# A change to a kernel

A Trainium2 kernel in raw Bass. Each change is traced through the code before it is run; then its result is given, and at the end why.

## The inputs

From the reference program:

~~~python
kernel_name = 'mk_conv_preact_d4_conv_nchw64_r2_c9aec5'
~~~

The reference program's inputs, by name, type and shape:

~~~text
x: float32 [4, 32, 96, 96]
L0_conv_w_qkv: float32 [96, 32]
L0_conv_rel_h: float32 [1, 14, 1, 4]
L0_conv_rel_w: float32 [1, 1, 14, 4]
L1_conv_W_ih: float32 [512, 32]
L1_conv_W_hh: float32 [512, 128]
L1_conv_b_ih: float32 [512]
L1_conv_b_hh: float32 [512]
L1_conv_W_lin: float32 [32, 128]
L1_conv_b_lin: float32 [32]
L2_conv_p_w: float32 [18, 32, 3, 3]
L2_conv_p_b: float32 [18]
L2_conv_m_w: float32 [9, 32, 3, 3]
L2_conv_m_b: float32 [9]
L2_conv_conv_w: float32 [32, 32, 3, 3]
L3_conv_M: float32 [8, 8]
~~~

## The kernel

This version passes the check below. Parts that the changes do not touch are left out, as marked.

~~~python
from contextlib import ExitStack
import concourse.bass as bass
from concourse import mybir
F32 = mybir.dt.float32
BF16 = mybir.dt.bfloat16
I32 = mybir.dt.int32
U32 = mybir.dt.uint32
ALU = mybir.AluOpType
ACT = mybir.ActivationFunctionType
AX = mybir.AxisListType
P = 128
B, C, H, W = 4, 32, 96, 96
HALO = 3
XROWS = HALO + H + 21
GN_EPS = 1e-5
XPARTS = 3
STATS = 24
def instance_stats(eng, x_rows, stats, mean_var, sem, loaded):
    flat = x_rows.rearrange("p h w -> p (h w)")
    n = H * W // 512
    for i in range(n):
        if i % (n // len(loaded)) == 0:
            eng.wait_ge(loaded[i // (n // len(loaded))], 16)
        eng.bn_stats(stats[:, 6 * i:6 * i + 6], flat[:, 512 * i:512 * (i + 1)]).then_inc(sem, 1)
    eng.wait_ge(sem, n)
    eng.bn_aggr(mean_var, stats[:, 0:6 * n]).then_inc(sem, 1)
    return n + 1
def known_stats(eng, pieces, mean_var, sem):
    eng.bn_aggr(mean_var, pieces[:, :]).then_inc(sem, 1)
    return 1
def is_first(i):
    return isinstance(i, int) and i == 0
def wait_apart(eng, sem, value, passed):
    eng.wait_ge(sem, value)
    eng.sem_inc(passed, 1)
BLOCK = 8
WIN = BLOCK + 2 * HALO
HEADS = 4
D = C // HEADS
NB = 6
KEYS = WIN * WIN
HKEYS = KEYS // 2
QS = BLOCK * BLOCK
NHB = H // BLOCK
SCOLS = NB * BLOCK + 2 * HALO
NTERM = 6
ROWS = NTERM * 2 * D
NFILL = 6
MISC = 13
def halo_attention_layer(nc, x_in, x, w_q, w_k, w_v, rel, head_mask, head_rows, identity, k_parts, q_parts,
                         stats_out):
    ctx = ExitStack()
    with ctx:
        def sb(name, shape, dt=F32):
            return ctx.enter_context(nc.sbuf_tensor("l0_" + name, shape, dt))
        def sem(name):
            return ctx.enter_context(nc.semaphore("l0_" + name))
# ... lines 58 to 68 left out
        ident = sb("ident", [P, P])
# ... lines 70 to 84 left out
        def ps(name):
            return ctx.enter_context(nc.psum_tensor("l0_" + name, [P, 512], F32))
        s_ps = [ps(f"s{i}") for i in range(2)]
        st_ps = [ctx.enter_context(nc.psum_tensor(f"l0_st{i}", [P, 1024], F32)) for i in range(2)]
# ... lines 89 to 94 left out
        pool_passed = sem("pool_passed")
# ... lines 96 to 129 left out
        EARLY = 13
        LOADS = 2
        STORES = 6
        USES = ([("q", 0), ("k", 0), ("k", 1)], [("k", 2), ("o", 0)], [("o", 1), ("v", 0)], [("v", 1), ("v", 2)])
        K_TERMS = (slice(0, 3), slice(3, 5), slice(5, 6))
        Q_TERMS = (slice(0, 3), slice(3, 5), slice(5, 6))
        x_img = x[:, HALO:HALO + H, :]
        def use_number(G, b, s):
            order = [u for u in (0, 1, "max", 2) if u == "max" or u < len(USES[b])]
            return G * MISC + (EARLY + sum(1 + len(USES[a]) for a in range(b)) + order.index(s))
        def last_use(b, s):
            b, s = (b, s - 1) if s else ((b - 1) % B, 2)
            return (b, s, *USES[b][s]) if s < len(USES[b]) else None
        block = ctx.enter_context(nc.Block())
        @block.sync
        def _(sp):
# ... lines 146 to 156 left out
            def store_k(G, half, i):
                sp.wait_ge(k_split, 3 * G + i + 1)
                terms = K_TERMS[i]
                sp.dma_start(k_parts[half, :, terms, :],
                             kp[:, i].rearrange("p b n -> p (b n)").unsqueeze(1).to_broadcast(
                                 [P, terms.stop - terms.start, NB * KEYS])).then_inc(parts_stored, 16)
            def store_q(G, half):
                sp.wait_ge(q_split, G + 1)
                for terms in Q_TERMS:
                    sp.dma_start(q_parts[half, :, terms, :],
                                 qp[:, 0:terms.stop - terms.start].rearrange("p i b s q -> p i (b s q)")).then_inc(parts_stored, 16)
            def load_stacks(G, half, load, used):
                wait_apart(sp, parts_stored, 16 * STORES * (G + 1), sp_passed)
                if used is not None:
                    sp.wait_ge(st_done, used)
                rows = slice(P // 2 * load, P // 2 * (load + 1))
                for stacks, parts in ((kst[0:ROWS, half, load].rearrange("p b a k n -> p (b a) (k n)"), k_parts),
                                      (qst[0:ROWS, half, load].rearrange("p b a k s q -> p (b a) (k s q)"), q_parts)):
                    sp.dma_start(stacks, parts[half, rows].rearrange("(g r) t n -> (r t) g n", r=2 * D)).then_inc(
                        stacked[half][load], 16)
            def place_maxima(U, par, half, b):
                sp.wait_ge(m_split, 2 * U + 2)
                for i in range(2):
                    sp.dma_start(qst[ROWS + i:ROWS + i + 1, half, b // 2, b % 2],
                                 mparts[0:2 * NB, par, i, :]).then_inc(m_placed[b], 16)
# ... lines 182 to 190 left out
            with sp.Fori(0, NHB) as hb:
                for half in range(2):
                    G = hb * 2 + half
                    for b in range(B):
                        U = G * B + b
# ... lines 196 to 214 left out
        def _(pool):
# ... lines 216 to 226 left out
            def windows(G, half):
                wait_apart(pool, strip_ready, G + 1, pool_passed)
                for blk in range(NB):
                    ins = pool.tensor_copy(xwin[:, half, blk, :].rearrange("p (i j) -> p i j", j=WIN),
                                           strip[:, half, :, BLOCK * blk:BLOCK * blk + WIN])
                ins.then_inc(win_ready, 1)
            def splits(G):
                if not is_first(G):
                    pool.wait_ge(parts_stored, 16 * STORES * G)
                wait_apart(pool, k32_ready, 3 * G + 3, pool_passed)
                pool.tensor_copy(kp[:, 0], k32[:, :, :]).then_inc(k_split, 1)
                pool.wait_ge(q_part, 2 * G + 1)
# ... lines 239 to 251 left out
            def add_attention(hb, G, half, i):
                if i == 0:
                    pool.wait_ge(strip_ready, G + 4 - half)
                pool.wait_ge(recip_done, 2 * G + i + 3)
                pool.tensor_tensor(sums_in[:, i, 0, :], sums_in[:, i, 0, :], sums_in[:, i, 1, :], ALU.mult).then_inc(quot_done, 1)
                pool.wait_ge(quot_done, 2 * G + i + 1)
                rows = x_img[:, bass.ds(hb * BLOCK + i * (BLOCK // 2), BLOCK // 2), NB * BLOCK * half:NB * BLOCK * (half + 1)]
                pool.tensor_tensor(rows, sums_in[:, i, 0, :].rearrange("p (i c) -> p i c", i=BLOCK // 2), rows,
                                   ALU.add).then_inc(x_added, 1)
                pool.wait_ge(x_added, 2 * G + i + 4)
            def body(hb, first=False):
                for half in range(2):
                    G = hb * 2 + half
                    splits(G + 2)
                    if not (first and half == 0):
                        for i in range(2):
                            add_attention(hb - (1 - half), G - 1, 1 - half, i)
                    pool.wait_ge(misc_done, use_number(G, 3, 1) + 1)
                    windows(G + 3, 1 - half)
# ... lines 271 to 276 left out
        def _(act):
# ... lines 278 to 283 left out
            def part_k(G):
                act.wait_ge(k_rest, G + 1)
                act.activation(kp[:, 1], k32[:, :, :], ACT.Copy).then_inc(k_split, 1)
            def part_q(G, i):
                if i == 0:
                    if not is_first(G):
                        act.wait_ge(parts_stored, 16 * STORES * G)
                    act.wait_ge(q32_ready, 2 * G + 2)
                else:
                    act.wait_ge(q_rest, G + 1)
                act.activation(qp[:, i], q32[:, :, :, :], ACT.Copy).then_inc(q_part, 1)
            def read_q(G, n):
                act.wait_ge(misc_done, n + 1)
                if not is_first(G):
                    act.wait_ge(q_split, G)
                for slot in range(2):
                    ins = act.activation(q32[:, :, slot, :], misc_ps[:, 0:NB * QS].rearrange("p (k q) -> p k q", q=QS),
                                         ACT.Copy, scale=hmask[:, slot:slot + 1])
                    ins.then_inc(q32_ready, 1)
                act.wait_ge(q32_ready, 2 * G + 2)
                act.sem_inc(misc_read, 1)
            def read_v(G, half, i, n):
                act.wait_ge(misc_done, n + 1)
                act.wait_ge(fills_set, 4)
                if not isinstance(G, int):
                    act.wait_ge(pv_done, G * 12 - 11)
                act.activation(v[:, half, 4 * i:4 * i + 4, :, :, 0:D].rearrange("p t b h d -> p t (b h) d"),
                               misc_ps[0:HKEYS, :].rearrange("p (t m d) -> p t m d", t=4, d=D), ACT.Copy).then_inc(v_ready, 1)
                act.wait_ge(v_ready, 3 * G + i + 1)
                act.sem_inc(misc_read, 1)
            def read_o(G, i, n):
                act.wait_ge(misc_done, n + 1)
                act.wait_ge(x_added, 2 * G + 1)
                act.activation(sums_in[:, i].rearrange("p k n -> p (k n)"), misc_ps[:, 0:NB * QS], ACT.Copy).then_inc(sums_in_done, 1)
                act.wait_ge(sums_in_done, 2 * G + i + 1)
                act.sem_inc(misc_read, 1)
            def exps(st, slot):
                act.wait_ge(st_done, st + 2)
                act.wait_ge(pv_done, st)
                act.activation(pt[:, slot].rearrange("p k a c n -> p (k a c n)"), st_ps[slot][0:HKEYS, :], ACT.Exp).then_inc(exp_done, 1)
# ... lines 324 to 333 left out
            PART_AT = {(0, 2): ("q", 0), (2, 1): ("q", 1), (2, 2): ("k", 1)}
            with act.Fori(0, NHB) as hb:
                for half in range(2):
                    G = hb * 2 + half
# ... lines 338 to 354 left out
        def _(dve):
# ... lines 356 to 361 left out
            dve.scalar_tensor_tensor(out=shift[:, :], in0=mv[:, 0:1], scalar=-1.0, in1=rstd[:, :],
                                     op0=ALU.mult, op1=ALU.mult).then_inc(pads_mean, 1)
            dve.wait_ge(x_pads_zero, 2)
            for rows in (slice(0, HALO), slice(HALO + H, XROWS)):
                dve.tensor_scalar(x[:, rows, :], x[:, rows, :], 0.0, mv[:, 0:1], ALU.mult, ALU.add).then_inc(pads_mean, 1)
            dve.wait_ge(consts_in, 16 * 16)
            dve.sem_inc(s_read, 2)
# ... lines 369 to 371 left out
            def load(hb, half):
                to, of = (slice(HALO, SCOLS), slice(0, SCOLS - HALO)) if half == 0 else \
                         (slice(0, SCOLS - HALO), slice(W - (SCOLS - HALO), W))
                dve.tensor_scalar(strip[:, half, :, to], x[:, bass.ds(hb * BLOCK, WIN), of], rstd[:, 0:1], shift[:, 0:1],
                                  ALU.mult, ALU.add).then_inc(strip_ready, 1)
            def read_k(G, i, n):
                dve.wait_ge(misc_done, n + 1)
                if i == 0 and not is_first(G):
                    dve.wait_ge(k_split, 3 * G)
                dve.tensor_tensor(k32[:, 2 * i:2 * i + 2, :], misc_ps[:, 0:2 * KEYS].rearrange("p (k n) -> p k n", n=KEYS),
                                  relb[:, :, :].rearrange("p i j -> p (i j)").unsqueeze(1).to_broadcast([P, 2, KEYS]),
                                  ALU.add).then_inc(k32_ready, 1)
                dve.wait_ge(k32_ready, 3 * G + i + 1)
                dve.sem_inc(misc_read, 1)
            def row_stats(hb):
                dve.wait_ge(x_added, 4 * hb + 7)
                for i in range(2):
                    rows = x_img[:, bass.ds(hb * BLOCK + i * (BLOCK // 2), BLOCK // 2), :]
                    dve.bn_stats(stats_out[:, bass.ds((hb * 2 + i) * 6, 6)],
                                 rows.rearrange("p h w -> p (h w)")).then_inc(rows_counted, 1)
            def row_max(U, par, j):
                f = U * NFILL + j
                dve.wait_ge(s_filled, f + 1)
                dve.tensor_reduce(mx[:, par, j // 3, 2 * (j % 3):2 * (j % 3) + 2],
                                  s_ps[j % 2][:, 0:2 * KEYS].rearrange("p (k n) -> p k n", n=KEYS), AX.X, ALU.max).then_inc(s_read, 1)
            def split_max(U, par, n, b_last, placed):
                dve.wait_ge(misc_done, n + 1)
                if placed is not None:
                    dve.wait_ge(m_placed[b_last], placed)
                src = misc_ps[0:2 * NB, 0:P]
                dve.tensor_scalar(mparts[:, par, 0, :], src, -1.0, None, ALU.mult).then_inc(m_split, 1)
                dve.wait_ge(m_split, 2 * U + 1)
                dve.scalar_tensor_tensor(out=mparts[:, par, 1, :], in0=src, scalar=-1.0, in1=mparts[:, par, 0, :],
                                         op0=ALU.mult, op1=ALU.subtract).then_inc(m_split, 1)
                dve.wait_ge(m_split, 2 * U + 2)
                dve.sem_inc(misc_read, 1)
            def read_sums(G, U, half, b):
                dve.wait_ge(misc_done, G * MISC + EARLY)
                dve.wait_ge(pv_done, U * 3 + 4)
                dve.tensor_copy(osb[:, half, b, :].rearrange("p (i k j) -> p k i j", i=BLOCK, j=BLOCK),
                                pv_ps[:, 0:NB * QS].rearrange("p (k i j) -> p k i j", i=BLOCK, j=BLOCK)).then_inc(pv_read, 1)
            def invert_sums(G, i):
                dve.wait_ge(sums_in_done, 2 * G + i + 1)
                dve.reciprocal(sums_in[:, i, 1, :], sums_in[:, i, 1, :]).then_inc(recip_done, 1)
# ... lines 416 to 431 left out
            INVERT_AT = {(2, 0): 0, (3, 0): 1}
            def body(hb, first=False):
                for half in range(2):
                    G = hb * 2 + half
                    for b in range(B):
                        U = G * B + b
# ... lines 438 to 463 left out
        def _(pe):
# ... lines 465 to 469 left out
            def use(kind, half, i, n):
# ... lines 471 to 476 left out
                elif kind == "o":
                    N = BLOCK * NB * BLOCK // 2
# ... lines 479 to 487 left out
                else:
                    for blk in range(NB):
                        mm = pe.matmul(misc_ps[:, QS * blk:QS * (blk + 1)], wq[:, :],
                                       strip[:, half, HALO:HALO + BLOCK, HALO + BLOCK * blk:HALO + BLOCK * (blk + 1)],
                                       start=True, stop=True)
                mm.then_inc(misc_done, 1)
            def maxima(U, par, n):
                pe.wait_ge(misc_read, n + 1)
                pe.wait_ge(s_read, U * NFILL + NFILL + 2)
                pe.transpose(misc_ps[0:2 * NB, 0:P], mx[:, par].rearrange("p a k -> p (a k)"), ident[:, :]).then_inc(misc_done, 1)
            def fill(U, half, b, j, uses):
                if j == 0 and b % 2 == 0:
                    pe.wait_ge(stacked[half][b // 2], 16 * LOADS * uses)
                f = U * NFILL + j
                pe.wait_ge(s_read, f + 1)
                for k in range(2):
                    blk = 2 * (j % 3) + k
                    mm = pe.matmul(s_ps[j % 2][:, KEYS * k:KEYS * (k + 1)],
                                   qst[0:ROWS, half, b // 2, b % 2, j // 3, blk].rearrange("p s q -> p (s q)"),
                                   kst[0:ROWS, half, b // 2, b % 2, j // 3, blk, :], start=True, stop=True)
                mm.then_inc(s_filled, 1)
            def turned_scores(st, slot, half, b, s, placed):
                if placed is not None:
                    pe.wait_ge(m_placed[b], placed)
                pe.wait_ge(exp_done, st)
                for k in range(2):
                    blk = 2 * s + k
                    for pair in range(2):
                        for chunk in range(2):
                            at = 512 * k + P * (2 * pair + chunk)
                            mm = pe.matmul(st_ps[slot][0:HKEYS, at:at + P],
                                           kst[0:ROWS + 2, half, b // 2, b % 2, pair, blk, HKEYS * chunk:HKEYS * (chunk + 1)],
                                           qst[0:ROWS + 2, half, b // 2, b % 2, pair, blk].rearrange("p s q -> p (s q)"), start=True, stop=True)
                mm.then_inc(st_done, 1)
            def sums(G, U, half, b, s, slot):
                if s == 0:
# ... lines 524 to 526 left out
                for k in range(2):
                    blk = 2 * s + k
                    for chunk in range(2):
                        for h in range(HEADS):
                            mm = pe.matmul(pv_ps[32 * h:32 * h + 2 * D, QS * blk:QS * (blk + 1)],
                                           v[:, half, 2 * blk + chunk, b, h, :],
                                           pt[:, slot, k, h // 2, chunk, QS * (h % 2):QS * (h % 2 + 1)],
                                           start=(chunk == 0), stop=(chunk == 1))
                mm.then_inc(pv_done, 1)
            for half in range(2):
                pe.wait_ge(strip_ready, half + 1)
# ... lines 538 to 550 left out
            with pe.Fori(0, NHB) as hb:
                for half in range(2):
                    G = hb * 2 + half
                    for b in range(B):
                        U = G * B + b
# ... lines 556 to 583 left out
def lstm_layer(nc, x, w_ih_rep, w_hh_t, bias_ih, bias_hh, w_lin_t, b_lin_rep, stats_in, stats_out):
    HID = 128
    STEPS = 4
    CHUNKS = ((0, 8), (8, 24), (24, 48), (48, 72), (72, 96))
    CHUNK = max(b - a for a, b in CHUNKS)
    NCH = len(CHUNKS)
    ctx = ExitStack()
    with ctx:
        def sb(name, shape, dt=F32):
            return ctx.enter_context(nc.sbuf_tensor("l1_" + name, shape, dt))
        def sem(name):
            return ctx.enter_context(nc.semaphore("l1_" + name))
# ... lines 596 to 617 left out
        gates_ps = [ctx.enter_context(nc.psum_tensor(f"l1_g{i}", [P, 512], F32)) for i in range(6)]
        lin_ps = [ctx.enter_context(nc.psum_tensor(f"l1_l{i}", [P, 512], F32)) for i in range(2)]
# ... lines 620 to 640 left out
        SLICE = [0, 2, 1, 3]
        FUNC = [ACT.Sigmoid, ACT.Tanh, ACT.Sigmoid, ACT.Sigmoid]
        x_img = x[:, HALO:HALO + H, :]
        def gate_ps(c, g):
            return gates_ps[3 * c + max(g - 1, 0)][:, (g == 1) * 2 * H:((g == 1) + 1) * 2 * H]
# ... lines 646 to 651 left out
            def copied(k):
                sp.wait_ge(stacked[k], 16 * 16)
                sp.sem_inc(xs_ready, (CHUNKS[k][1] - CHUNKS[k][0]) // (2 * STEPS))
# ... lines 655 to 668 left out
            def then(ins):
                nonlocal n
                ins.then_inc(pool_step, 1)
                n += 1
                pool.wait_ge(pool_step, n)
# ... lines 674 to 712 left out
            def gates(i, c):
                for g in range(4):
                    act.wait_ge(gates_done[c], 4 * i + max(g + 1, 2))
                    if g == 0:
                        act.wait_ge(hid_done[c], i + 1)
                    act.activation(gate[:, c, g, :], gate_ps(c, g), FUNC[g],
                                   bias=bias[:, SLICE[g]:SLICE[g] + 1]).then_inc(gates_act[c], 1)
            def cells(i, c):
                act.wait_ge(cell_done[c], i + 1)
                act.activation(tcell[:, c, :], cell[:, c, :], ACT.Tanh).then_inc(tanh_done[c], 1)
# ... lines 723 to 728 left out
        def _(dve):
# ... lines 730 to 736 left out
            part0, part1, part2 = (part[:, 0, i, 0:CHUNKS[0][1]] for i in range(3))
            dve.tensor_scalar(y, xt[:, 0:CHUNKS[0][1], :], mv[:, 0:1], rstd[:, 0:1], ALU.subtract, ALU.mult).then_inc(dve_prep, 1)
            dve.wait_ge(part_cast, 1)
            dve.tensor_tensor(y, y, part0, ALU.subtract).then_inc(dve_prep, 1)
# ... lines 741 to 744 left out
            def cell_ops(i, c):
                dve.wait_ge(gates_act[c], 4 * i + 6)
                dve.tensor_tensor(prod[:, c, 0], gate[:, c, 0], gate[:, c, 1], ALU.mult).then_inc(prods_done[c], 1)
                dve.wait_ge(gates_act[c], 4 * i + 7)
                dve.tensor_tensor(prod[:, c, 1], gate[:, c, 2], cell[:, c], ALU.mult).then_inc(prods_done[c], 1)
                dve.wait_ge(prods_done[c], 2 * i + 2)
                dve.tensor_tensor(cell[:, c], prod[:, c, 0], prod[:, c, 1], ALU.add).then_inc(cell_done[c], 1)
            def hid_ops(i, c, s):
                dve.wait_ge(gates_act[c], 4 * i + 8)
                dve.wait_ge(tanh_done[c], i + 1)
                dve.tensor_tensor(hid[:, c, (s + 1) % 2], gate[:, c, 3], tcell[:, c], ALU.mult).then_inc(hid_done[c], 1)
            def add_linear(group, j):
                dve.wait_ge(lin_done, 2 * STEPS * (group + 1))
                cols = x_img[:, :, bass.ds(group * STEPS, STEPS)]
                ps = lin_ps[j][:, 0:STEPS * H].rearrange("p (t f) -> p f t", f=H)
                dve.scalar_tensor_tensor(out=cols, in0=ps, scalar=blin[:, 0:1], in1=cols,
                                         op0=ALU.add, op1=ALU.add).then_inc(lin_added, 1)
            def column_stats(group):
                dve.wait_ge(lin_added, group + 3)
                dve.bn_stats(stats_out[:, bass.ds(group * 6, 6)],
                             x_img[:, :, bass.ds(group * STEPS, STEPS)]).then_inc(columns_counted, 1)
            def body(k, first=False):
                for j in range(2):
                    group = k * 2 + j
                    for s in range(STEPS):
                        for c in range(2):
                            cell_ops(group * STEPS + s, c)
                            hid_ops(group * STEPS + s, c, s)
                        if s == 1 and not (first and j == 0):
                            add_linear(group - 1, 1 - j)
                        if s == 2 and not (first and j == 0):
                            column_stats(group - 1)
# ... lines 777 to 783 left out
        def _(pe):
            pe.wait_ge(w_split, 1)
            pe.wait_ge(state_zero, 2)
            def step_gates(i, c, s):
                xin = xs[:, 2 * c:2 * c + 2, bass.ds(i, 1), :]
                for g in range(4):
                    w = slice(HID * SLICE[g], HID * (SLICE[g] + 1))
                    if g != 1:
                        pe.wait_ge(gates_act[c], 4 * i + max(g + 1, 2))
                    pe.matmul(gate_ps(c, g), wa[:, w], xin, start=True, stop=False)
                    pe.matmul(gate_ps(c, g), wb[:, w], xin, start=False, stop=False)
                    if g == 0:
                        pe.wait_ge(hid_done[c], i + 1)
                    pe.matmul(gate_ps(c, g), whh[:, w], hid[:, c, s % 2], start=False, stop=True).then_inc(gates_done[c], 1)
            def linear(i, c, s, j):
                pe.wait_ge(hid_done[c], i + 2)
                for b in (2 * c, 2 * c + 1):
                    mm = pe.matmul(lin_ps[j][32 * b:32 * b + 32, s * H:(s + 1) * H], wlin[:, :],
                                   hid[:, c, (s + 1) % 2, (b % 2) * H:(b % 2 + 1) * H], start=True, stop=True)
                mm.then_inc(lin_done, 1)
            def body(k, first=False):
                pe.wait_ge(xs_ready, k + 1)
# ... lines 806 to 825 left out
NTAP = 9
PADW = W + 2
NOFF = 2 * NTAP
NOUT = NOFF + NTAP
GROUP = 4
TILEW = 32
NCOL = W // TILEW
NGROUP = H // GROUP
NPREP = NGROUP + 2
NTILE = NPREP * NCOL
TABROWS = GROUP * NPREP
TABLE = TABROWS * PADW * B
def deformable_layer(nc, x, conv_w, pix_bias, pix_base, group_step, batch_base, identity, out_w, table,
                     stats_in, stats_out):
    ROWS = GROUP + 2
    SW = PADW + 1
    TURNS = GROUP + 1
    HALF = GROUP // 2
    COPIES = GROUP
    STEPS = 14
    PREP = 3
    ctx = ExitStack()
    with ctx:
        def sb(name, shape, dt=F32):
            return ctx.enter_context(nc.sbuf_tensor("l2_" + name, shape, dt))
        def sem(name):
            return ctx.enter_context(nc.semaphore("l2_" + name))
# ... lines 853 to 857 left out
        ident = sb("ident", [P, P])
# ... lines 859 to 871 left out
        gt = sb("gt", [P, NCOL, B, NOFF])
        frac = sb("frac", [P, NCOL, B, NOFF])
        rest = sb("rest", [P, NCOL, B, NOFF])
        mask = sb("mask", [P, NCOL, B, NTAP])
        mx0 = sb("mx0", [P, NCOL, B, NTAP])
        mx1 = sb("mx1", [P, NCOL, B, NTAP])
        idxf = sb("idxf", [P, NCOL, B, NTAP])
        index = sb("index", [P, NTILE, B * NTAP], I32)
        weight = sb("weight", [P, NTILE, B, NTAP, 4])
        tidx = sb("tidx", [P, NCOL, B * NTAP], I32)
        RING = B
        got = sb("got", [P, RING, NTAP, 4 * C])
        red = sb("red", [P, 2, NTAP, 2 * C])
        samp = sb("samp", [P, 2, NTAP, C])
        sampt = sb("sampt", [3 * C, 2, 3, P])
        def ps(name):
            return ctx.enter_context(nc.psum_tensor("l2_" + name, [P, 512], F32))
        off_ps = ps("off")
        offt_ps = ps("offt")
        tab_ps = [ps(f"tab{i}") for i in range(2)]
        samp_ps = [ps(f"samp{i}") for i in range(2)]
        out_ps = [ps("out0"), ps("out1"), tab_ps[0]]
        turn_ps = [*tab_ps, *samp_ps, out_ps[0]]
        ident_in = sem("ident_in")
        consts_in = sem("consts_in")
        cw_zero = sem("cw_zero")
        pool_passed = sem("pool_passed")
# ... lines 899 to 904 left out
        off_done = sem("off_done")
        off_out = sem("off_out")
        offt_done = sem("offt_done")
        raw_done = sem("raw_done")
        mask_done = sem("mask_done")
        chain = sem("chain")
        tab_turned = sem("tab_turned")
        tab_copied = [sem(f"tab_copied{i}") for i in range(2)]
        tab_stored = [[sem(f"tab_stored{i}{h}") for h in range(2)] for i in range(2)]
        tidx_ready = sem("tidx_ready")
        gathered = [sem(f"gathered{i}") for i in range(RING)]
        weighted = sem("weighted")
        reduced = sem("reduced")
        summed = sem("summed")
        x_added = sem("x_added")
        rows_counted = sem("rows_counted")
        samp_turned = sem("samp_turned")
        sampt_ready = sem("sampt_ready")
        convolved = sem("convolved")
        x_img = x[:, HALO:HALO + H, :]
        x_pad = x[:, HALO - 1:XROWS, :]
        PREPARED = NPREP + 1
        def turns(engine):
            found, copies = {}, 0
            for r in range(engine, TURNS, 2):
                copies += (r > 0) + (r < GROUP)
                found[r] = copies
            return found
        def table_rows(eng, g2, g, j, engine, copy):
            started = 0
            for r in turns(engine):
                for above in (1, 0):
                    if 0 <= r - above < GROUP:
                        if (r - above) // HALF >= started:
                            eng.wait_ge(tab_stored[j][started], 16 * (g2 + 1))
                            started += 1
                        src = turn_ps[r][0:PADW, 0:2 * P].rearrange("p (s b c) -> p b s c", s=2, b=B)
                        half = slice(2 * C, 4 * C) if above else slice(0, 2 * C)
                        copy(tab[:, j, r - above, :, half].rearrange("p b (s c) -> p b s c", s=2), src,
                             TURNS * (g + 1) + r + 1).then_inc(tab_copied[engine], 1)
        block = ctx.enter_context(nc.Block())
        @block.sync
        def _(sp):
            sp.dma_start(ident[:, :], identity).then_inc(ident_in, 16)
            sp.wait_ge(cw_zero, 1)
            for b in range(B):
# ... lines 951 to 957 left out
            def store_table(g, j):
                for h in range(2):
                    for engine in range(2):
                        sp.wait_ge(tab_copied[engine], COPIES * (g + 1) + (h + 1) * COPIES // 2)
                    sp.dma_start(table.rearrange("(r s b) k -> s r (b k)", s=PADW, b=B)[:, bass.ds(g * GROUP + HALF * h, HALF), :],
                                 tab[:, j, HALF * h:HALF * (h + 1)].rearrange("s r b k -> s r (b k)")).then_inc(tab_stored[j][h], 16)
# ... lines 964 to 967 left out
        def _(pool):
            pool.memset(cw[:, :, :], 0.0).then_inc(cw_zero, 1)
            pool.memset(eps[:, :], GN_EPS).then_inc(eps_set, 1)
            pool.memset(strip[:, :, :, :], 0.0).then_inc(pads_zero, 1)
            for j in range(2):
                for h in range(2):
                    pool.wait_ge(tab_stored[j][h], 16 * (NPREP // 2 + 1))
            with pool.Fori(0, NGROUP) as g:
                for c in range(NCOL):
                    t = g * NCOL + c
                    wait_apart(pool, tidx_ready, t + 1, pool_passed)
                    for b in range(B):
                        wait_apart(pool, reduced, t * B + b + 1, pool_passed)
                        for n in range(NTAP):
                            at = tidx[:, c, b * NTAP + n:b * NTAP + n + 1].bitcast(U32)
                            pool.indirect_dma_start(
                                out=got[:, b, n, :], out_offset=None, in_=table,
                                in_offset=bass.IndirectOffsetOnAxis(ap=at, axis=0)).then_inc(gathered[b], 16)
        @block.scalar
        def _(act):
            act.wait_ge(eps_set, 1)
            act.wait_ge(dve_prep, 1)
            act.activation(std[:, :], mv[:, 1:2], ACT.Sqrt, bias=eps[:, :]).then_inc(std_ready, 1)
            act.wait_ge(dve_prep, PREP)
            act.wait_ge(pads_zero, 1)
# ... lines 993 to 999 left out
            def prepare(g, j):
                if not is_first(g):
                    act.wait_ge(tab_turned, TURNS * g)
                act.activation(strip[:, j, :, 1:1 + W], x_pad[:, bass.ds(g * GROUP, ROWS), :], ACT.Identity,
                               bias=shift[:, 0:1], scale=rstd[:, 0:1]).then_inc(strip_ready, 1)
            def copy(out, src, turned):
                act.wait_ge(tab_turned, turned)
                return act.activation(out, src, ACT.Copy)
            def prepare_again(g):
                if not is_first(g):
                    act.wait_ge(off_done, g)
                act.activation(strip[:, 0, :, 1:1 + W], x_pad[:, bass.ds(g * GROUP, ROWS), :], ACT.Identity,
                               bias=shift[:, 0:1], scale=rstd[:, 0:1]).then_inc(strip_ready, 1)
            def offsets(g):
                act.wait_ge(off_done, g + 1)
                act.wait_ge(offt_done, g + 1)
                act.activation(ot[:, :, :], off_ps[0:B * NOUT, 0:NCOL * P].rearrange("p (c n) -> p c n", n=P),
                               ACT.Copy).then_inc(off_out, 1)
            def masks(g):
                act.wait_ge(raw_done, g + 2)
                act.wait_ge(chain, STEPS * g + 1)
                act.activation(mask[:, :, :, :], raw[:, :, :, NOFF:NOUT], ACT.Sigmoid).then_inc(mask_done, 1)
# ... lines 1022 to 1026 left out
                    table_rows(act, g2, g, j, 0, copy)
            act.wait_ge(tab_turned, TURNS * (NPREP + 1))
            act.wait_ge(strip_ready, PREPARED)
            for g in range(2):
                prepare_again(g)
                offsets(g)
                masks(g)
            with act.Fori(0, NGROUP) as g:
                prepare_again(g + 2)
                for c in range(NCOL):
                    for b in range(B):
                        u = (g * NCOL + c) * B + b
                        act.wait_ge(samp_turned, u + 1)
                        act.wait_ge(convolved, u + 1)
                        act.activation(sampt[:, b % 2, :, :], samp_ps[b % 2][0:3 * C, 0:3 * P].rearrange("p (g n) -> p g n", g=3),
                                       ACT.Copy).then_inc(sampt_ready, 1)
                    if c == 0:
                        offsets(g + 2)
                    if c == 1:
                        masks(g + 2)
        @block.vector
        def _(dve):
            n = known_stats(dve, stats_in, mv[:, :], dve_prep)
            dve.wait_ge(std_ready, 1)
            dve.reciprocal(rstd[:, :], std[:, :]).then_inc(dve_prep, 1)
            dve.wait_ge(dve_prep, n + 1)
            dve.scalar_tensor_tensor(out=shift[:, :], in0=mv[:, 0:1], scalar=-1.0, in1=rstd[:, :],
                                     op0=ALU.mult, op1=ALU.mult).then_inc(dve_prep, 1)
            dve.tensor_scalar(x[:, 0:HALO, :], x[:, 0:HALO, :], 0.0, mv[:, 0:1], ALU.mult, ALU.add).then_inc(pads_mean, 1)
            dve.tensor_scalar(x[:, HALO + H:XROWS, :], x[:, HALO + H:XROWS, :], 0.0, mv[:, 0:1],
                              ALU.mult, ALU.add).then_inc(pads_mean, 1)
            dve.sem_inc(raw_done, 1)
            dve.sem_inc(chain, 1)
            def both(one):
                return one.unsqueeze(2).to_broadcast([P, NCOL, B, one.shape[2]])
            def group_math(g):
                start = g * STEPS + 1
                k = 0
                def step(ins):
                    nonlocal k
                    ins.then_inc(chain, 1)
                    k += 1
                    dve.wait_ge(chain, start + k)
                dve.wait_ge(offt_done, g + 2)
                turned = offt_ps[:, 0:NCOL * P].rearrange("p (c n) -> p c n", n=P)[:, :, 0:B * NOUT].rearrange(
                    "p c (b o) -> p c b o", b=B)
                bias = pbias[:, :].unsqueeze(1).unsqueeze(1).to_broadcast([P, NCOL, B, NOUT])
                dve.tensor_tensor(raw[:, :, :, :], turned, bias, ALU.add).then_inc(raw_done, 1)
                dve.wait_ge(raw_done, g + 2)
                step(dve.tensor_tensor(pos[:, :, :, :], raw[:, :, :, 0:NOFF], both(base[:, :, :]), ALU.add))
                step(dve.tensor_scalar(pos[:, :, :, :], pos[:, :, :, :], 0.0, float(PADW - 1), ALU.max, ALU.min))
                step(dve.tensor_copy(posi[:, :, :, :], pos[:, :, :, :]))
                step(dve.tensor_copy(flo[:, :, :, :], posi[:, :, :, :]))
                step(dve.tensor_tensor(gt[:, :, :, :], flo[:, :, :, :], pos[:, :, :, :], ALU.is_gt))
                step(dve.tensor_tensor(flo[:, :, :, :], flo[:, :, :, :], gt[:, :, :, :], ALU.subtract))
                step(dve.tensor_tensor(frac[:, :, :, :], pos[:, :, :, :], flo[:, :, :, :], ALU.subtract))
                step(dve.tensor_scalar(rest[:, :, :, :], frac[:, :, :, :], -1.0, 1.0, ALU.mult, ALU.add))
                step(dve.scalar_tensor_tensor(out=idxf[:, :, :, :], in0=flo[:, :, :, 0:NTAP], scalar=float(PADW),
                                              in1=flo[:, :, :, NTAP:NOFF], op0=ALU.mult, op1=ALU.add))
                for c in range(NCOL):
                    ins = dve.scalar_tensor_tensor(
                        out=index[:, bass.ds(g * NCOL + c, 1), :].rearrange("p o (b n) -> p (o b) n", b=B), in0=idxf[:, c],
                        scalar=float(B), in1=bbase[:, :, :], op0=ALU.mult, op1=ALU.add)
                step(ins)
                dve.wait_ge(mask_done, g + 1)
                step(dve.tensor_tensor(mx0[:, :, :, :], mask[:, :, :, :], rest[:, :, :, 0:NTAP], ALU.mult))
                step(dve.tensor_tensor(mx1[:, :, :, :], mask[:, :, :, :], frac[:, :, :, 0:NTAP], ALU.mult))
                for q, (mx, fy) in enumerate(((mx0, rest), (mx0, frac), (mx1, rest), (mx1, frac))):
                    for c in range(NCOL):
                        ins = dve.tensor_tensor(weight[:, bass.ds(g * NCOL + c, 1), :, :, q].rearrange("p o b n -> p (o b) n"),
                                                mx[:, c], fy[:, c, :, NTAP:NOFF], ALU.mult)
                step(ins)
                step(dve.tensor_tensor(base[:, :, :], base[:, :, :], step4[:, :, :], ALU.add))
                assert k == STEPS
            def copy(out, src, turned):
                dve.wait_ge(tab_turned, turned)
                return dve.tensor_copy(out, src)
            with dve.Fori(0, NPREP // 2) as g2:
                for j in range(2):
                    table_rows(dve, g2, g2 * 2 + j, j, 1, copy)
            dve.wait_ge(consts_in, 16 * 9)
            group_math(0)
            dve.sem_inc(reduced, RING)
            def tile_index(t, c):
                dve.tensor_copy(tidx[:, c, :], index[:, bass.ds(t, 1), :].rearrange("p o n -> p (o n)")).then_inc(tidx_ready, 1)
            def unit(t, c, b):
                u = t * B + b
                dve.wait_ge(gathered[b], 16 * NTAP * (t + 1))
                corners = got[:, b, :, :].rearrange("p n (k c) -> p (n k) c", c=C)
                w = weight[:, bass.ds(t, 1), b, :, :].rearrange("p o n k -> p (o n k)").unsqueeze(2).to_broadcast([P, NTAP * 4, C])
                dve.tensor_tensor(corners, corners, w, ALU.mult).then_inc(weighted, 1)
                dve.wait_ge(weighted, u + 1)
                dve.tensor_tensor(red[:, b % 2], got[:, b, :, 0:2 * C], got[:, b, :, 2 * C:4 * C], ALU.add).then_inc(reduced, 1)
                dve.wait_ge(reduced, u + 1 + RING)
                dve.tensor_tensor(samp[:, b % 2], red[:, b % 2, :, 0:C], red[:, b % 2, :, C:2 * C], ALU.add).then_inc(summed, 1)
            tile_index(0, 0)
            group_math(1)
            with dve.Fori(0, NGROUP) as g:
                for c in range(NCOL):
                    t = g * NCOL + c
                    tile_index(t + 1, (c + 1) % NCOL)
                    for b in range(B):
                        if b >= 2:
                            dve.wait_ge(samp_turned, t * B + b - 1)
                        unit(t, c, b)
                    dve.wait_ge(convolved, t * B + B + 2)
                    dve.wait_ge(strip_ready, PREPARED + 2 + g)
                    rows = x_img[:, bass.ds(g * GROUP, GROUP), TILEW * c:TILEW * (c + 1)]
                    dve.tensor_tensor(rows, out_ps[c][:, 0:P].rearrange("p (h w) -> p h w", w=TILEW), rows,
                                      ALU.add).then_inc(x_added, 1)
                    if c == 1:
                        group_math(g + 2)
                dve.wait_ge(x_added, g * NCOL + NCOL)
                dve.bn_stats(stats_out[:, bass.ds(g * 6, 6)],
                             x_img[:, bass.ds(g * GROUP, GROUP), :].rearrange("p h w -> p (h w)")).then_inc(rows_counted, 1)
        @block.tensor
        def _(pe):
# ... lines 1144 to 1147 left out
            def turn_rows(g, j):
                pe.wait_ge(strip_ready, g + 1)
                for r in range(TURNS):
                    pe.wait_ge(tab_copied[r % 2], COPIES * g + turns(r % 2)[r])
                    for s in range(2):
                        mm = pe.transpose(turn_ps[r][0:PADW, P * s:P * (s + 1)], strip[:, j, r, s:s + PADW], ident[:, :])
                    mm.then_inc(tab_turned, 1)
            def offsets(g):
                pe.wait_ge(strip_ready, PREPARED + 1 + g)
                pe.wait_ge(off_out, g + 1)
                dst = off_ps[0:B * NOUT, 0:NCOL * P]
                for tap in range(NTAP):
                    dy, dx = tap // 3, tap % 3
                    src = strip[:, 0, dy:dy + GROUP, dx:dx + W].rearrange("p h (c w) -> p c h w", w=TILEW)
                    mm = pe.matmul(dst, cw[:, tap, :], src, start=(tap == 0), stop=(tap == NTAP - 1))
                mm.then_inc(off_done, 1)
            def turn_offsets(g):
                pe.wait_ge(off_out, g + 2)
                pe.wait_ge(raw_done, g + 1)
                for c in range(NCOL):
                    mm = pe.transpose(offt_ps[:, P * c:P * c + B * NOUT], ot[:, c, :], ident[0:B * NOUT, 0:B * NOUT])
                mm.then_inc(offt_done, 1)
            with pe.Fori(0, NPREP // 2) as g2:
                for j in range(2):
                    turn_rows(g2 * 2 + j, j)
            pe.wait_ge(consts_in, 16 * 9)
            for g in range(2):
                offsets(g)
                turn_offsets(g)
            for engine in range(2):
                pe.wait_ge(tab_copied[engine], COPIES * (NPREP + 1))
            pe.sem_inc(convolved, 2)
            with pe.Fori(0, NGROUP) as g:
                offsets(g + 2)
                for c in range(NCOL):
                    t = g * NCOL + c
                    for b in range(B):
                        u = t * B + b
                        pe.wait_ge(summed, u + 1)
                        for q in range(3):
                            mm = pe.transpose(samp_ps[b % 2][0:3 * C, P * q:P * (q + 1)],
                                              samp[:, b % 2, 3 * q:3 * q + 3, :].rearrange("p n c -> p (n c)"), ident[:, :])
                        mm.then_inc(samp_turned, 1)
                        pe.wait_ge(sampt_ready, u + 1)
                        for q in range(3):
                            mm = pe.matmul(out_ps[c][C * b:C * (b + 1), 0:P], wout[:, q, :], sampt[:, b % 2, q, :],
                                           start=(q == 0), stop=(q == 2))
                        mm.then_inc(convolved, 1)
                    if c == 0:
                        turn_offsets(g + 2)
def block_transform_layer(nc, x, m_left, m_right, same_block, identity, out, stats_in):
    BS = 8
    PAIR = 2 * BS
    NPAIR = W // PAIR
    NROW = H // BS
    FIRST = 4
    PREP = 3 + 2
    ctx = ExitStack()
    with ctx:
        def sb(name, shape, dt=F32):
            return ctx.enter_context(nc.sbuf_tensor("l3_" + name, shape, dt))
        def sem(name):
            return ctx.enter_context(nc.semaphore("l3_" + name))
# ... lines 1211 to 1219 left out
        ident = sb("ident", [P, P])
        xr = sb("xr", [P, 2, NPAIR, P])
        xt = sb("xt", [P, 2, NPAIR, P])
        t_ps = [[ctx.enter_context(nc.psum_tensor(f"l3_t{j}{i}", [P, 512], F32)) for i in range(2)] for j in range(2)]
        o_ps = [[ctx.enter_context(nc.psum_tensor(f"l3_o{j}{i}", [P, 512], F32)) for i in range(2)] for j in range(2)]
# ... lines 1225 to 1237 left out
        HALVES = ((0, FIRST), (FIRST, NPAIR))
        block = ctx.enter_context(nc.Block())
        @block.sync
        def _(sp):
            for dst, src in ((ml, m_left), (mr, m_right), (same, same_block), (ident, identity)):
                sp.dma_start(dst[:, :], src).then_inc(consts_in, 16)
            with sp.Fori(0, NROW) as r:
                sp.wait_ge(row_added, 2 * r + 6)
                sp.dma_start(out_rows[:, bass.ds(r * BS, BS), :], x_img[:, bass.ds(r * BS, BS), :]).then_inc(stored, 16)
            sp.wait_ge(stored, 16 * NROW)
        @block.gpsimd
        def _(pool):
            pool.memset(eps[:, :], GN_EPS).then_inc(eps_set, 1)
# ... lines 1251 to 1256 left out
            def normalise(r, j):
                act.wait_ge(row_turned, r + 1)
                rows = x_below[:, bass.ds(r * BS, BS), :].rearrange("p h (c w) -> p c h w", w=PAIR)
                act.activation(xr[:, j].rearrange("p c (h w) -> p c h w", w=PAIR), rows, ACT.Identity, bias=shift[:, 0:1],
                               scale=rstd[:, 0:1]).then_inc(row_normed, 1)
            def evacuate(r, j):
                act.wait_ge(row_turned, r + 3)
                act.wait_ge(row_multiplied, r + 1)
                for i, (a, b) in enumerate(HALVES):
                    act.activation(xt[:, j, a:b, :], t_ps[j][i][:, 0:P * (b - a)].rearrange("p (c n) -> p c n", n=P),
                                   ACT.Copy).then_inc(turned_out, 1)
# ... lines 1268 to 1275 left out
        def _(dve):
            n = known_stats(dve, stats_in, mv[:, :], dve_prep)
            def then(ins):
                nonlocal n
                ins.then_inc(dve_prep, 1)
                n += 1
                dve.wait_ge(dve_prep, n)
# ... lines 1283 to 1290 left out
            dve.sem_inc(row_added, 4)
            def add(r, j):
                dve.wait_ge(row_multiplied, r + 3)
                for i, (a, b) in enumerate(HALVES):
                    rows = x_img[:, bass.ds(r * BS, BS), PAIR * a:PAIR * b].rearrange("p h (c w) -> p c h w", w=PAIR)
                    ps = o_ps[j][i][:, 0:P * (b - a)].rearrange("p (c h w) -> p c h w", h=BS, w=PAIR)
                    dve.wait_ge(row_normed, r + 1)
                    dve.tensor_tensor(rows, ps, rows, ALU.add).then_inc(row_added, 1)
            with dve.Fori(0, NROW // 2) as pair:
                r = pair * 2
# ... lines 1301 to 1303 left out
        def _(pe):
# ... lines 1305 to 1309 left out
            def turn(r, j):
                pe.wait_ge(row_normed, r + 1)
                pe.wait_ge(turned_out, 2 * r + 2)
                for c in range(NPAIR):
                    i = c // FIRST
                    mm = pe.transpose(t_ps[j][i][:, P * (c - FIRST * i):P * (c - FIRST * i + 1)],
                                      xr[:, j, c, :], ident[:, :])
                mm.then_inc(row_turned, 1)
            def multiply(r, j):
                pe.wait_ge(turned_out, 2 * r + 6)
                pe.wait_ge(row_added, 2 * r + 2)
                for c in range(NPAIR):
                    i = c // FIRST
                    mm = pe.matmul(o_ps[j][i][:, P * (c - FIRST * i):P * (c - FIRST * i + 1)],
                                   xt[:, j, c, :], kron[:, :], start=True, stop=True)
                mm.then_inc(row_multiplied, 1)
            turn(0, 0)
            with pe.Fori(0, NROW // 2) as pair:
# ... lines 1328 to 1332 left out
def network(nc, x_in, l0, l1, l2, l3, out):
    table = nc.dram_tensor("sample_table", [TABLE, 4 * C], F32, kind="Internal").ap()
    k_parts = nc.dram_tensor("k_parts", [2, P, NTERM, NB * KEYS], BF16, kind="Internal").ap()
    q_parts = nc.dram_tensor("q_parts", [2, P, NTERM, NB * 2 * QS], BF16, kind="Internal").ap()
    with ExitStack() as ctx:
        x = ctx.enter_context(nc.sbuf_tensor("x", [P, XROWS, W], F32))
        counted = [ctx.enter_context(nc.sbuf_tensor(f"counted{i}", [P, 6 * STATS], F32)) for i in range(3)]
        halo_attention_layer(nc, x_in, x, *l0, k_parts, q_parts, counted[0])
        lstm_layer(nc, x, *l1, counted[0], counted[1])
        deformable_layer(nc, x, *l2, table, counted[1], counted[2])
        block_transform_layer(nc, x, *l3, out, counted[2])
def kernel(**inputs):
# ... lines 1345 to 1350 left out
    def put(name, array):
        array = np.ascontiguousarray(array)
        arrays[name] = array
        return nc.dram_tensor(name, array.shape, mybir.dt.from_np(array.dtype), kind="ExternalInput").ap()
# ... lines 1355 to 1365 left out
    l0 = [put("w_q", w_qkv[0:C].T), put("w_k", w_qkv[C:2 * C].T), put("w_v", w_qkv[2 * C:3 * C].T),
          put("rel", np.tile(rel, (P // D, 1))), put("head_mask", head_mask),
          put("head_rows", head_rows.reshape(P, 2 * C)), identity]
    hid = a["L1_conv_W_hh"].shape[1]
    l1 = [put("w_ih", np.tile(a["L1_conv_W_ih"].T, (B, 1))), put("w_hh", a["L1_conv_W_hh"].T),
          put("b_ih", a["L1_conv_b_ih"].reshape(4, hid).T), put("b_hh", a["L1_conv_b_hh"].reshape(4, hid).T),
          put("w_lin", a["L1_conv_W_lin"].T), put("b_lin", np.tile(a["L1_conv_b_lin"], B)[:, None])]
# ... lines 1373 to 1392 left out
    out = nc.dram_tensor("out", list(a["x"].shape), F32, kind="ExternalOutput").ap()
# ... lines 1394 to 1397 left out
~~~

## The check

Each version is built for the chip and then run in the instruction-level simulator with its race detector on. The run must end, and the outputs must be finite and agree with the reference within bounds. A version can fail by a data race, a semaphore race, a deadlock, NaN or inf, wrong values, a read of memory that it has not written, or a refusal by the build. The simulator fills memory that was never written with NaN and refuses most reads of bytes that still belong to an earlier tile.

## Change 1, to the kernel above

~~~diff
--- before.py
+++ after.py
@@ -881,8 +881,7 @@
         tidx = sb("tidx", [P, NCOL, B * NTAP], I32)
         RING = B
         got = sb("got", [P, RING, NTAP, 4 * C])
-        red = sb("red", [P, 2, NTAP, 2 * C])
-        samp = sb("samp", [P, 2, NTAP, C])
+        prods = sb("prods", [P, 2, 4, NTAP, C])
         sampt = sb("sampt", [3 * C, 2, 3, P])
         def ps(name):
             return ctx.enter_context(nc.psum_tensor("l2_" + name, [P, 512], F32))
@@ -914,8 +913,6 @@
         tidx_ready = sem("tidx_ready")
         gathered = [sem(f"gathered{i}") for i in range(RING)]
         weighted = sem("weighted")
-        reduced = sem("reduced")
-        summed = sem("summed")
         x_added = sem("x_added")
         rows_counted = sem("rows_counted")
         samp_turned = sem("samp_turned")
@@ -977,7 +974,7 @@
                     t = g * NCOL + c
                     wait_apart(pool, tidx_ready, t + 1, pool_passed)
                     for b in range(B):
-                        wait_apart(pool, reduced, t * B + b + 1, pool_passed)
+                        wait_apart(pool, weighted, t * B + b + 1, pool_passed)
                         for n in range(NTAP):
                             at = tidx[:, c, b * NTAP + n:b * NTAP + n + 1].bitcast(U32)
                             pool.indirect_dma_start(
@@ -1036,7 +1033,7 @@
                 for c in range(NCOL):
                     for b in range(B):
                         u = (g * NCOL + c) * B + b
-                        act.wait_ge(samp_turned, u + 1)
+                        act.wait_ge(samp_turned, u + 3)
                         act.wait_ge(convolved, u + 1)
                         act.activation(sampt[:, b % 2, :, :], samp_ps[b % 2][0:3 * C, 0:3 * P].rearrange("p (g n) -> p g n", g=3),
                                        ACT.Copy).then_inc(sampt_ready, 1)
@@ -1106,19 +1103,15 @@
                     table_rows(dve, g2, g2 * 2 + j, j, 1, copy)
             dve.wait_ge(consts_in, 16 * 9)
             group_math(0)
-            dve.sem_inc(reduced, RING)
             def tile_index(t, c):
                 dve.tensor_copy(tidx[:, c, :], index[:, bass.ds(t, 1), :].rearrange("p o n -> p (o n)")).then_inc(tidx_ready, 1)
             def unit(t, c, b):
                 u = t * B + b
                 dve.wait_ge(gathered[b], 16 * NTAP * (t + 1))
-                corners = got[:, b, :, :].rearrange("p n (k c) -> p (n k) c", c=C)
-                w = weight[:, bass.ds(t, 1), b, :, :].rearrange("p o n k -> p (o n k)").unsqueeze(2).to_broadcast([P, NTAP * 4, C])
-                dve.tensor_tensor(corners, corners, w, ALU.mult).then_inc(weighted, 1)
-                dve.wait_ge(weighted, u + 1)
-                dve.tensor_tensor(red[:, b % 2], got[:, b, :, 0:2 * C], got[:, b, :, 2 * C:4 * C], ALU.add).then_inc(reduced, 1)
-                dve.wait_ge(reduced, u + 1 + RING)
-                dve.tensor_tensor(samp[:, b % 2], red[:, b % 2, :, 0:C], red[:, b % 2, :, C:2 * C], ALU.add).then_inc(summed, 1)
+                w = weight[:, bass.ds(t, 1), b, :, :].rearrange("p o n k -> p (o n) k").unsqueeze(3).to_broadcast([P, NTAP, 4, C])
+                dve.wait_ge(samp_turned, u + 1)
+                dve.tensor_tensor(prods[:, b % 2].rearrange("p k n c -> p n k c"), got[:, b].rearrange("p n (k c) -> p n k c", c=C),
+                                  w, ALU.mult).then_inc(weighted, 1)
             tile_index(0, 0)
             group_math(1)
             with dve.Fori(0, NGROUP) as g:
@@ -1126,8 +1119,6 @@
                     t = g * NCOL + c
                     tile_index(t + 1, (c + 1) % NCOL)
                     for b in range(B):
-                        if b >= 2:
-                            dve.wait_ge(samp_turned, t * B + b - 1)
                         unit(t, c, b)
                     dve.wait_ge(convolved, t * B + B + 2)
                     dve.wait_ge(strip_ready, PREPARED + 2 + g)
@@ -1177,16 +1168,19 @@
             for engine in range(2):
                 pe.wait_ge(tab_copied[engine], COPIES * (NPREP + 1))
             pe.sem_inc(convolved, 2)
+            pe.sem_inc(samp_turned, 2)
             with pe.Fori(0, NGROUP) as g:
                 offsets(g + 2)
                 for c in range(NCOL):
                     t = g * NCOL + c
                     for b in range(B):
                         u = t * B + b
-                        pe.wait_ge(summed, u + 1)
+                        pe.wait_ge(weighted, u + 1 + RING)
                         for q in range(3):
-                            mm = pe.transpose(samp_ps[b % 2][0:3 * C, P * q:P * (q + 1)],
-                                              samp[:, b % 2, 3 * q:3 * q + 3, :].rearrange("p n c -> p (n c)"), ident[:, :])
+                            for k in range(4):
+                                mm = pe.matmul(samp_ps[b % 2][0:3 * C, P * q:P * (q + 1)],
+                                               prods[:, b % 2, k, 3 * q:3 * q + 3, :].rearrange("p n c -> p (n c)"), ident[:, :],
+                                               start=(k == 0), stop=(k == 3))
                         mm.then_inc(samp_turned, 1)
                         pe.wait_ge(sampt_ready, u + 1)
                         for q in range(3):
~~~

### Trace

1. The hunks, in the diff's order.
- Buffers: `red` and `samp` go; `prods` [P, 2, 4, NTAP, C] F32 arrives.
- Semaphores: `reduced` and `summed` go; `weighted` stays.
- Pool: the wait before the gathers into `got[:, b]` moves from `reduced` to `weighted`, same threshold `t * B + b + 1`.
- Scalar: the wait on `samp_turned` goes from `u + 1` to `u + 3`.
- Vector: `dve.sem_inc(reduced, RING)` goes; `unit` becomes one multiply into `prods[:, b % 2]`, preceded by a wait on `samp_turned`.
- Vector loop: the `if b >= 2` wait on `samp_turned` goes.
- Tensor: `pe.sem_inc(samp_turned, 2)` is added; the wait on `summed` becomes `weighted, u + 1 + RING`; each transpose becomes four accumulating matmuls into `samp_ps[b % 2]`.

2. Space. `red` took 2·9·64·4 = 4608 bytes per partition and `samp` 2·9·32·4 = 2304, together 6912. `prods` takes 2·4·9·32·4 = 9216. Growth is 2304 bytes; the total cannot be formed, as declarations are left out.

3. Operands of the new multiply. The output `prods[:, b % 2].rearrange("p k n c -> p n k c")` has free dims 9, 4, 32 with steps 32, 288, 1. The input `got[:, b]` viewed as `p n k c` is 9, 4, 32 with steps 128, 32, 1. The weight view starts as p, o=1, n=9, k=4, becomes `p (o n) k`, and broadcasts to [P, 9, 4, 32] with a zero last step. All three are partition plus three free dims. A shape of that rank already occurs on a vector `tensor_tensor` with a middle broadcast, `both(base[:, :, :])`. Weight index `q` runs over corners in the order `(mx0, rest), (mx0, frac), (mx1, rest), (mx1, frac)`, which matches the k slots of `got` exactly as the old flattened multiply did. The values are consistent.

4. Operands of the new matmuls. The stationary operand is `prods[:, b % 2, k, 3 * q:3 * q + 3, :]` flattened to 96 contiguous F32 columns; the moving operand is `ident[:, :]`, 128 columns; the output is 96 partitions by 128 columns of `samp_ps[b % 2]`, columns 128q to 128q+127, at most 384 of 512. The Trainium skill's TensorE page gives a matmul as lhsT.T @ rhs, so each one adds the transposed product of corner k. The sum over k = 0..3 equals the former `samp`, transposed.

5. Does `start=(k == 0)` for q = 1 harm the finished q = 0 columns? The Trainium skill's PSUM page says the first matmul of a group clears the written bits of the whole bank over the quadrants written, not the data. The groups follow one another: q = 0 receives all four matmuls before q = 1 starts. No open group loses its bits, so q = 0 keeps its data.

6. `samp_turned` counts. Tensor adds 2 before the loop, then 1 per unit. After unit u's matmuls the value is u + 3, which is what scalar now waits for. Vector waits `u + 1` before writing `prods[:, b % 2]`: at u = 0 that is 1, at u = 1 it is 2, both met by the initial 2. At u = 2 it is 3, reached when unit 0's matmuls, readers of slot 0, are done. At u = 50 it is 51, reached after unit 48, the earlier reader of that slot. At the last unit, u = 24·3·4 − 1 = 287, it is 288, after unit 285. The reuse distance of two slots is right.

7. `samp_ps` reuse. Unit u+2 writes bank b % 2 again; tensor has by then passed `pe.wait_ge(sampt_ready, u + 1)` for unit u and unit u+1, so scalar's read of the bank is finished.

8. `weighted` counts. Question: does `weighted` start with the offset that its readers assume? Formerly `dve.sem_inc(reduced, RING)` put 4 on `reduced`, so pool's waits for 1, 2, 3, 4 at t = 0 passed without any unit having run. Pool now executes `wait_apart(pool, weighted, t * B + b + 1, pool_passed)`, which at t = 0, b = 0 needs `weighted` at 1. Tensor's `u + 1 + RING` needs 5 for unit 0, so it too assumes a start of 4.

9. Who increments `weighted`? The one printed increment is `.then_inc(weighted, 1)` on the new multiply in `unit`. The `sem_inc(reduced, RING)` line is deleted, and the lines added in that vector hunk hold no `sem_inc` on `weighted`. The initial 2 added on tensor goes to `samp_turned`. Could an unprinted, unchanged line add 4 to `weighted`? In the passing code `dve.wait_ge(weighted, u + 1)` directly guarded the read of the just-multiplied `got`; with 4 already on it the wait would have been met before the multiply, leaving a read-after-write on vector unordered. So the start value is 0.

10. First trip, by hand. Pool passes `wait_apart(pool, tidx_ready, 1, ...)` once `tile_index(0, 0)` has run, then stops at `weighted >= 1` with the value 0. No `indirect_dma_start` has been issued, so `gathered[0]` stays at 0. Vector finishes `group_math(1)`, enters the loop, runs `tile_index(1, 1)`, then enters `unit(0, 0, 0)`, whose first line is `dve.wait_ge(gathered[b], 16 * NTAP * (t + 1))`, that is `gathered[0] >= 144`. The 144 come only from pool's nine gathers, and the first increment of `weighted` comes only from the multiply after this wait. Each engine waits for the other.

11. The rest then stands still as well. Tensor runs `offsets(2)` when its inputs are ready and stops at `weighted >= 5`. Scalar stops at `samp_turned >= 3`, with the value 2. Nothing else can raise `weighted`, on any schedule.

12. Could something be met sooner? The first two layers are untouched, and in this layer the table phase, `group_math(0)` and `group_math(1)` are untouched. The multiply, the first access to `prods`, never runs, so neither a race nor an unwritten read can come from it. A refusal by the build was tested in steps 3 and 4 and none showed.

13. Weighing. Reuse distances, values and operand shapes hold. The missing start value of RING on `weighted` closes a cycle between pool and vector at the first gather, certain on every schedule. The forecast is a deadlock.

Verdict before the run: it deadlocks (chance of passing: 3 in 100).

### Result

The version deadlocked.

~~~text
DeadlockException: Deadlock detected!
simulate(): machine quiescent with 40 timeline(s) still parked — deadlock:
  Core 0: PL waits for DVE, DVE waits for PL.
  The program has branches, so an instruction said to be still to come may never run.
  Core 0: PL is stuck at I-5226 (EventSemaphore, just before kernel.py:980): l2_weigh
~~~

## Trying a fix

Steps 8 to 10 found this: PL is stuck at the wait whose name is cut at `l2_weigh`, which fits `weighted`. The vector engine must supply the missing `RING` before its loop. Lowering thresholds instead would drop the four free slots of `got`.

~~~diff
--- before.py
+++ after.py
@@ -1104,4 +1104,5 @@
             dve.wait_ge(consts_in, 16 * 9)
             group_math(0)
+            dve.sem_inc(weighted, RING)
             def tile_index(t, c):
                 dve.tensor_copy(tidx[:, c, :], index[:, bass.ds(t, 1), :].rearrange("p o n -> p (o n)")).then_inc(tidx_ready, 1)
~~~

With 4 on `weighted`, pool's wait for u + 1 is met by unit u - 4's multiply, the last reader of that `got` slot, and tensor's u + 5 by unit u's own. The gathers of the first four units start freely. The count ends at 292. New paths now run for the first time: the permuted multiply, the accumulating matmuls and the `samp_turned` offsets. Their counts hold when recounted, and the build has evidently accepted the space, so a pass is likely. Chance of passing: 92 in 100.

The patched version passed the check.

The run confirms the one line in the simulator, though the patched version was not run on a chip. It cures the fault: the credit is restored where the old one stood, no order is added, and nothing of the change is given up. "would drop the four free slots" is not true of every lowering, so the credit is one repair and not the only one. With `t * B + b + 1 - RING` on the pool from the fifth unit on, no wait on `weighted` there for the first four units, and `u + 1` on the tensor engine, the counts would leave all four slots free (not run).

## Why change 1 failed

The rule comes from the code: a ring whose waits count the slots that are free at the start needs that count on the semaphore they wait on. Before the change, `dve.sem_inc(reduced, RING)` supplied that count.

A chip would hang too (not run): the Trainium skill's page on debugging hangs names unsatisfiable semaphore waits as a usual cause.

The trace in hindsight. The forecast was right, and steps 8 to 10 decided it. The figures 2304 bytes, 288 units, 51 after unit 48 and 288 after unit 285 recount correctly. In step 10 the wait on `gathered[b]` is the first instruction of `unit`, not its first line, which is `u = t * B + b`; the cycle is the same. Step 9 had to argue about left-out lines, and did so from the passing code's `dve.wait_ge(weighted, u + 1)`; the result and the one-line repair settle that doubt. The patched version also bears out the operand shapes, the accumulation and the two-slot reuse in the simulator.

To carry over. When a ring's free-slot wait is moved to another semaphore, check that the initial credit moves with it or that the thresholds no longer count it, by running the first trip with the new semaphore at its true start value.
